# A change to a kernel

A Trainium2 kernel in raw Bass. Each change is traced through the code before it is run; then its result is given, and at the end why.

## The inputs

From the reference program:

~~~python
kernel_name = 'mk_recurrent_d1_jaxref_r8_69c168'
~~~

The reference program's inputs, by name, type and shape:

~~~text
L0_attn_x: float32 [8, 256, 128]
L0_attn_Wq: float32 [128, 128]
L0_attn_Wk: float32 [128, 128]
L0_attn_Wv: float32 [128, 128]
L0_attn_Wp: float32 [128, 128]
L0_attn_bp: float32 [128]
L0_attn_conv_w: float32 [128, 3]
L0_attn_conv_b: float32 [128]
L0_ffn_Wqkv: float32 [6, 128, 3072]
L0_ffn_q_scale: float32 [6, 64]
L0_ffn_k_scale: float32 [6, 64]
L0_ffn_Wo: float32 [6, 1024, 128]
L0_ffn_ln_g: float32 [6, 128]
L0_ffn_ln_b: float32 [6, 128]
L0_ffn_W1: float32 [6, 128, 682]
L0_ffn_b1: float32 [6, 682]
L0_ffn_W2: float32 [6, 341, 128]
L0_ffn_b2: float32 [6, 128]
~~~

## The kernel

This version passes the check below. Parts that the changes do not touch are left out, as marked.

~~~python
from contextlib import ExitStack
import numpy as np
import concourse.bass as bass
from concourse import mybir
F32 = mybir.dt.float32
F32R = mybir.dt.float32r
BF16 = mybir.dt.bfloat16
ALU = mybir.AluOpType
ACT = mybir.ActivationFunctionType
AX = mybir.AxisListType.X
P = 128
BATCHES, TOKENS, DIM = 8, 256, 128
DEPTH, HEADS, HEAD, WINDOW = 6, 16, 64, 32
INNER = HEADS * HEAD
FF = DIM * 4 * 2 // 3
QK_SCALE = 8.0
ALL = BATCHES * TOKENS
TILES = TOKENS // P
OCTET = 8 * HEAD
PAIRS = OCTET // P
CHUNKS = INNER // P
UNITS = 4
STEPS = DEPTH * BATCHES
LAG = 3
SLICES = 8
SLICE = 3 * INNER // SLICES
FF_ROWS = [min(P, FF - P * i) for i in range((FF + P - 1) // P)]
FF_N = len(FF_ROWS)
MASKED = -1.0e30
SQ_SCALE = 2.0 ** 16
LN_EPS = 1e-5
LINEAR_HEAD = DIM // HEADS
PRE_DVE = ["center", "var", "newton_a", "newton_b", "rstd", "xn", "keep", "q_neg", "k_neg", "v_copy",
           "conv_mid", "conv_left", "conv_right", "q_feat", "k_feat", "kv_state", "k_state", "den",
           "den_inv", "attn", "mix"]
PRE_ACT = ["square", "ln", "rsqrt", "q_exp", "k_exp", "out"]
PRE_PE = ["mean", "var", "qkv", "state", "read", "out"]
def build(nc, x, wq, wk, wv, wp, bp, conv_w, conv_b, wqkv, q_scale, k_scale, wo, ln_g, ln_b, w1, b1, w2, b2,
          rotary, masks, eye, head_block, out):
    with ExitStack() as ctx:
        def sb(name, shape, dt=F32):
            return ctx.enter_context(nc.sbuf_tensor(name, shape, dt))
        def bank(name):
            return ctx.enter_context(nc.psum_tensor(name, [P, 512], F32))
        def sem(name):
            return ctx.enter_context(nc.semaphore(name))
        x_in = sb("x_in", [P, ALL])
        x_run = sb("x_run", [P, ALL])
        s_out = sb("s_out", [P, ALL])
        w_hi = sb("w_hi", [P, 2 * 3 * INNER], F32R)
        w_lo = sb("w_lo", [P, 2 * 3 * INNER], F32R)
        w_raw = sb("w_raw", [P, 2 * SLICE])
# ... lines 53 to 58 left out
        table = sb("table", [P, DEPTH * 4 * TILES * HEAD])
# ... lines 60 to 63 left out
        xs_hi = sb("xs_hi", [P, TOKENS], F32R)
        xs_lo = sb("xs_lo", [P, TOKENS], F32R)
# ... lines 66 to 86 left out
        xs = sb("xs", [P, TOKENS])
# ... lines 88 to 97 left out
        qsc = attn_t[:, 6:8, :].rearrange("p a b -> p (a b)")
        ksc = prob[:, 0, 0:DEPTH * HEAD]
        rot_sb = squares[:, 0, 0:4 * TILES * HEAD]
        mask_f = qk[:, 0].rearrange("p a b -> p (a b)")
        ps_q, ps_k, ps_v, ps_qs, ps_tk, ps_po, ps_a, ps_f = (
            bank(n) for n in ("ps_q", "ps_k", "ps_v", "ps_qs", "ps_tk", "ps_po", "ps_a", "ps_f"))
        x_loaded, consts_loaded, raw_loaded, out_stored = sem("x_loaded"), sem("consts_loaded"), sem("raw_loaded"), sem("out_stored")
        wo_loaded, w1_loaded, w2_loaded, ln_loaded = (sem("wo_loaded_0"), sem("wo_loaded_1")), sem("w1_loaded"), sem("w2_loaded"), sem("ln_loaded")
        v_shifted = [sem(f"v_shifted_{j}") for j in range(UNITS)]
        pool_ready, zeros_ready = sem("pool_ready"), sem("zeros_ready")
        consts_ready, w_split, w_rounded = sem("consts_ready"), sem("w_split"), sem("w_rounded")
        pre_pe, pre_act, pre_dve = sem("pre_pe"), sem("pre_act"), sem("pre_dve")
        x_ready, xs_rounded, xs_ready = sem("x_ready"), sem("xs_rounded"), sem("xs_ready")
        q_done, k_done, v_done = sem("q_done"), sem("k_done"), sem("v_done")
        tq_done, tk_done, pt_done, s_done, o_done = sem("tq_done"), sem("tk_done"), sem("pt_done"), sem("s_done"), sem("o_done")
        wo_half_done, wo_done, mean_done, var_done, ff1_done, ff2_done = sem("wo_half_done"), sem("wo_done"), sem("mean_done"), sem("var_done"), sem("ff1_done"), sem("ff2_done")
        q_squared, k_squared, v_copied, q_turned, k_turned, p_turned, exp_done, attn_copied = (
            sem(n) for n in ("q_squared", "k_squared", "v_copied", "q_turned", "k_turned", "p_turned", "exp_done", "attn_copied"))
        ssq_logged, rn_started, ln_squared, ln_logged, ln_started, ff1_copied, gelu_done, silu_exp = (
            sem(n) for n in ("ssq_logged", "rn_started", "ln_squared", "ln_logged", "ln_started", "ff1_copied", "gelu_done", "silu_exp"))
        q_scaled, k_scaled, ssq_done, ssq_clamped, rn_step, rnorm_done = (
            sem(n) for n in ("q_scaled", "k_scaled", "ssq_done", "ssq_clamped", "rn_step", "rnorm_done"))
# ... lines 120 to 124 left out
        CONSTS = 16 * 16
        def live(u):
            return not isinstance(u, int) or 0 <= u < UNITS * STEPS
        def live_batch(m):
            return not isinstance(m, int) or 0 <= m < STEPS
        def wait(eng, s, value):
            if not isinstance(value, int) or value > 0:
                eng.wait_ge(s, value)
        def columns(m):
            if isinstance(m, int):
                return slice(m % BATCHES * TOKENS, m % BATCHES * TOKENS + TOKENS)
            return bass.ds(m % BATCHES * TOKENS, TOKENS)
        def span(start, size):
            return slice(start, start + size) if isinstance(start, int) else bass.ds(start, size)
        def iterations(eng, body):
            for n in range(LAG):
                body(n)
            with eng.Fori(LAG, STEPS) as n:
                body(n)
            for n in range(STEPS, STEPS + LAG):
                body(n)
        silu_e = squares[:].rearrange("p a b -> p (a b)")
        def silu_at(n, j):
            if not isinstance(n, int) or n < STEPS:
                return []
            slot = UNITS * (n - STEPS) + j
            if 1 <= slot < BATCHES:
                return [slot - 1]
            return [BATCHES - 1] if slot == UNITS * (LAG - 1) + 2 else []
        block = ctx.enter_context(nc.Block())
        @block.sync
        def _(sp):
            for b in range(BATCHES):
                sp.dma_start(x_in[:, columns(b)], x[:, columns(b)]).then_inc(x_loaded, 16)
            for dst, src in ((rot_sb, rotary), (qsc[:, 0:DEPTH * HEAD], q_scale.partition_broadcast(P)),
                             (ksc, k_scale.partition_broadcast(P)), (wqt, wq), (wkvt[:, 0:P], wk),
                             (wkvt[:, P:2 * P], wv), (wpt, wp), (bp_sb, bp), (conv_sb, conv_w), (convb_sb, conv_b),
                             (block_sb, head_block), (ident[:], eye), (mask_f, masks)):
                sp.dma_start(dst, src).then_inc(consts_loaded, 16)
            def load_slice(k):
                half = k % 2 * SLICE
                if isinstance(k, int):
                    wait(sp, raw_loaded, 16 * k)
                    wait(sp, w_split, k - 1)
                else:
                    sp.wait_ge(w_split, k)
                sp.dma_start(w_raw[:, span(half, SLICE)],
                             wqkv[k] if isinstance(k, int) else wqkv[bass.ds(k, 1)].rearrange("a p c -> (a p) c")
                             ).then_inc(raw_loaded, 16)
            def layer_of(t, l):
                return t[l] if isinstance(l, int) else t[bass.ds(l, 1)].rearrange("a p c -> (a p) c")
            def load_wo(l, h):
                wait(sp, (wo_half_done, wo_done)[h], BATCHES * l)
                cols = slice(h * CHUNKS // 2 * DIM, (h + 1) * CHUNKS // 2 * DIM)
                sp.dma_start(wo_sb[:].rearrange("p c d -> p (c d)")[:, cols],
                             (wo[l] if isinstance(l, int) else layer_of(wo, l))[:, cols]).then_inc(wo_loaded[h], 16)
            def load_ln(l):
                wait(sp, xn_ready, BATCHES * l)
                sp.dma_start(ln_sb[:, 0:1], layer_of(ln_g, l)).then_inc(ln_loaded, 16)
                sp.dma_start(ln_sb[:, 1:2], layer_of(ln_b, l)).then_inc(ln_loaded, 16)
            def load_w1(l):
                wait(sp, ff1_copied, FF_N * BATCHES * l)
                sp.dma_start(w1_sb[:], layer_of(w1, l)).then_inc(w1_loaded, 16)
                sp.dma_start(b1_sb[:], layer_of(b1, l)).then_inc(w1_loaded, 16)
            def load_w2(l):
                if not isinstance(l, int) or l > 0:
                    sp.wait_ge(x_ready, BATCHES + BATCHES * l)
                sp.dma_start(w2_sb[:].rearrange("p c d -> p (c d)"), layer_of(w2, l)).then_inc(w2_loaded, 16)
                sp.dma_start(b2_sb[:], layer_of(b2, l)).then_inc(w2_loaded, 16)
            def shift_v(n, j):
                wait(sp, v_copied, UNITS * n + j + 1)
                sp.dma_start(v_back[WINDOW:P, j, :], v_own[0:P - WINDOW, j, :]).then_inc(v_shifted[j], 16)
                if j % 2:
                    sp.dma_start(v_back[0:WINDOW, j, :], v_own[P - WINDOW:P, j - 1, :]).then_inc(v_shifted[j], 16)
# ... lines 199 to 204 left out
            for k in range(2, SLICES):
                load_slice(k)
            def body(n, b=3, l=0, slices=True):
                if slices:
                    load_slice(n + SLICES)
                for j in range(UNITS):
                    shift_v(n, j)
                    if b == 0 and j >= 2:
                        load_wo(l, j - 2)
                    if b == 1 and j == 3:
                        load_ln(l)
                    if b == 2 and j == 0:
                        load_w1(l)
                    if b == 2 and j == 2:
                        load_w2(l)
# ... lines 220 to 235 left out
            for b in range(BATCHES):
                wait(sp, final, b + 1)
                sp.dma_start(out[:, columns(b)], s_out[:, columns(b)]).then_inc(out_stored, 16)
            sp.wait_ge(out_stored, 16 * BATCHES)
        @block.gpsimd
        def _(pool):
            nc.gpsimd.memset(q_bd[:], 0.0)
            nc.gpsimd.memset(p_bd[:], 0.0)
            nc.gpsimd.memset(k_t[:, :, :, 0:WINDOW], 0.0)
            nc.gpsimd.memset(v_back[0:WINDOW, 0:UNITS:2, :], 0.0)
            nc.gpsimd.memset(ff_a[:], 0.0)
            nc.gpsimd.memset(ff_g[:], 0.0).then_inc(zeros_ready, 1)
            def heads(t):
                return t.rearrange("p (h d) -> p h d", d=HEAD)
            def add_halves(u, s):
                for i, scaled, added in ((0, q_scaled, q_added), (1, k_scaled, k_added)):
                    pool.wait_ge(scaled, u + 1)
                    nc.gpsimd.tensor_tensor(qk[:, s, i, :], qk[:, s, i, :], qk_rot[:, s, i, :],
                                            ALU.add).then_inc(added, 1)
            def normalise(u, s):
                pool.wait_ge(rnorm_done, u + 1)
                for i, added, normed in ((0, q_added, q_normed), (1, k_added, k_normed)):
                    pool.wait_ge(added, u + 1)
                    nc.gpsimd.tensor_tensor(heads(qk[:, s, i, :]), heads(qk[:, s, i, :]),
                                            rnorm[:, s, 8 * i:8 * i + 8].unsqueeze(2).to_broadcast([P, 8, HEAD]),
                                            ALU.mult).then_inc(normed, 1)
            def divide(u, s):
                pool.wait_ge(inv_done, u + 1)
                nc.gpsimd.tensor_tensor(heads(prob[:, s, :]), heads(prob[:, s, :]),
                                        row_inv[:, s, :].unsqueeze(2).to_broadcast([P, 8, HEAD]),
                                        ALU.mult).then_inc(p_normed, 1)
            def ff_gate(m):
                pool.wait_ge(gelu_done, m + 1)
                nc.gpsimd.tensor_tensor(ff_a[:], ff_a[:], ff_g[:], ALU.mult).then_inc(ff_mixed, 1)
            def body(n):
                for j in range(UNITS):
                    u = UNITS * n + j
                    if live(u - 2):
                        divide(u - 2, j % 2)
                    if live(u):
                        add_halves(u, j % 2)
                    if j == 1 and live_batch(n - 3):
                        ff_gate(n - 3)
                    if live(u):
                        normalise(u, j % 2)
            iterations(pool, body)
        @block.tensor
        def _(pe):
            def mm(o, lhs, rhs, start, stop, **kw):
                return nc.tensor.matmul(o, lhs, rhs, start=start, stop=stop, **kw)
            pe.wait_ge(x_loaded, 16 * BATCHES)
            pe.wait_ge(consts_ready, 1)
            pe.wait_ge(pool_ready, 1)
            with pe.Fori(0, BATCHES) as b:
                def dve(step):
                    pe.wait_ge(pre_dve, b * len(PRE_DVE) + PRE_DVE.index(step) + 1)
                def act(step, ago=0):
                    pe.wait_ge(pre_act, b * len(PRE_ACT) + PRE_ACT.index(step) + 1)
                xn_b = pre[:, 0:TOKENS]
                mm(ps_q[:, 0:TOKENS], mean_w[:], x_in[:, columns(b)], True, True).then_inc(pre_pe, 1)
                act("square")
                mm(ps_k[:, 0:TOKENS], mean_w[:], pre[:, 512:768], True, True).then_inc(pre_pe, 1)
                dve("xn")
                mm(ps_qs[:, 0:TOKENS], wqt, xn_b, True, True)
                for t in range(TILES):
                    last = mm(ps_tk[:, 256 * t:256 * t + 256], pre[:, P * t:P * t + P], wkvt, True, True)
                last.then_inc(pre_pe, 1)
                dve("k_feat")
                kf = pre[:, 1024:1280]
# ... lines 305 to 307 left out
                for t in range(TILES):
                    last = mm(ps_v[:, P:2 * P], kf[:, P * t:P * t + P], ones, t == 0, t == TILES - 1)
                last.then_inc(pre_pe, 1)
                dve("k_state")
                qf = pre[:, 768:1024]
                mm(ps_a[:, 0:TOKENS], lnt[:, 0, 0:P], qf, True, True)
                mm(ps_a[:, TOKENS:2 * TOKENS], lnt[:, 1, 0:P], qf, True, True).then_inc(pre_pe, 1)
                dve("mix")
                mm(ps_f[:, 0:TOKENS], wpt, lnt[:, 5, :], True, True).then_inc(pre_pe, 1)
                act("out")
            def turn_qk(u, i, s):
                ps, normed, read, done = ((ps_qs, q_normed, sub_done, tq_done), (ps_tk, k_normed, k_turned, tk_done))[i]
                wait(pe, read, u)
                pe.wait_ge(normed, u + 1)
                for c in range(PAIRS):
                    last = nc.tensor.transpose(ps[:, P * c:P * c + P], qk[:, s, i, P * c:P * c + P], ident[:])
                last.then_inc(done, 1)
            def turn_p(u, s):
                wait(pe, attn_copied, u)
                pe.wait_ge(p_normed, u + 1)
                for c in range(PAIRS):
                    last = nc.tensor.transpose(ps_po[:, P * c:P * c + P], prob[:, s, P * c:P * c + P], ident[:])
                last.then_inc(pt_done, 1)
            def project(n, j, i, ps, free, done):
                u = UNITS * n + j
                octet, tile = j // 2, j % 2
                if j == 0 and i == 0:
                    pe.wait_ge(xs_ready, n + 1)
                    pe.wait_ge(w_split, n // BATCHES * SLICES + SLICES)
                wait(pe, free, u)
                toks = slice(P * tile, P * tile + P)
                cols = span(n // BATCHES % 2 * (3 * INNER) + i * INNER + octet * OCTET, OCTET)
                mm(ps[:], xs_hi[:, toks], w_hi[:, cols], True, False)
                mm(ps[:], xs_hi[:, toks], w_lo[:, cols], False, False)
                mm(ps[:], xs_lo[:, toks], w_hi[:, cols], False, True).then_inc(done, 1)
            def scores(u, j, s):
                octet, tile = j // 2, j % 2
                pe.wait_ge(q_turned, u + 1)
                pe.wait_ge(k_turned, u + 1)
                mm(ps_qs[:], ident_b[:], mask_b[:, tile, :], True, True)
                for odd in range(2):
                    for c in range(PAIRS):
                        for half in range(2):
                            w = 2 * half + odd
                            g = 2 * c + half
                            last = mm(ps_qs[64 * odd:64 * odd + 64, 64 * g:64 * g + 64],
                                      q_bd[:, s, 4 * c + w].rearrange("p a b -> p (a b)"),
                                      k_t[:, octet, c, WINDOW * (4 * tile + w):WINDOW * (4 * tile + w) + 64],
                                      False, True, skip_group_check=True)
                last.then_inc(s_done, 1)
# ... lines 358 to 370 left out
            def out_projection(m, h):
                if h == 0:
                    wait(pe, mid_done, m)
                pe.wait_ge(attn_copied, UNITS * m + 2 * h + 2)
                pe.wait_ge(wo_loaded[h], m // BATCHES * 16 + 16)
                for c in range(CHUNKS // 2):
                    c += h * CHUNKS // 2
                    last = mm(ps_a[:, 0:TOKENS], wo_sb[:, c, :], attn_t[:, c, :], c == 0, c == CHUNKS - 1)
                last.then_inc((wo_half_done, wo_done)[h], 1)
            def ln_mean(m):
                pe.wait_ge(xs_shifted, 2 * m + 2)
                mm(ps_a[:, TOKENS:2 * TOKENS], mean_w[:], xs[:], True, True).then_inc(mean_done, 1)
            def ln_variance(m):
                pe.wait_ge(ln_squared, m + 1)
                wait(pe, ff1_copied, FF_N * m)
                mm(ps_f[:, 0:TOKENS], mean_w[:], lnt[:, 0, :], True, True).then_inc(var_done, 1)
            def ff_up(m, i):
                rows = FF_ROWS[i]
                if i == 0:
                    wait(pe, x_ready, BATCHES + m)
                    pe.wait_ge(xn_ready, m + 1)
                    pe.wait_ge(w1_loaded, m // BATCHES * 32 + 32)
                else:
                    pe.wait_ge(ff1_copied, FF_N * m + i)
                mm(ps_f[0:rows, 0:TOKENS], w1_sb[:, P * i:P * i + rows], xn[:], True, True)
                mm(ps_f[0:rows, TOKENS:2 * TOKENS], w1_sb[:, FF + P * i:FF + P * i + rows], xn[:], True, True
                   ).then_inc(ff1_done, 1)
            def ff_down(m):
                if live_batch(m + 1):
                    pe.wait_ge(var_ready, m + 2)
                pe.wait_ge(ff_mixed, m + 1)
                pe.wait_ge(w2_loaded, m // BATCHES * 32 + 32)
                for i, rows in enumerate(FF_ROWS):
                    last = mm(ps_f[:, 0:TOKENS], w2_sb[0:rows, i, :], ff_a[0:rows, i, :], i == 0, i == FF_N - 1)
                last.then_inc(ff2_done, 1)
            def body(n):
                for j in range(UNITS):
                    u = UNITS * n + j
                    for i, ps, free, done in ((0, ps_q, q_squared, q_done), (1, ps_k, k_squared, k_done)):
                        if live(u):
                            project(n, j, i, ps, free, done)
                        if live(u - 1):
                            turn_qk(u - 1, i, (j - 1) % 2)
                    if live(u):
                        project(n, j, 2, ps_v, v_copied, v_done)
                    if live(u - 1):
                        scores(u - 1, (j - 1) % UNITS, (j - 1) % 2)
                    if live(u - 2):
                        turn_p(u - 2, j % 2)
                    if j == 0 and live_batch(n - 3):
                        ff_up(n - 3, 2)
                    if j == 1 and live_batch(n - 1):
                        out_projection(n - 1, 0)
                    if j == 2 and live_batch(n - 2):
                        ff_up(n - 2, 0)
                    if j == 3 and live_batch(n - 1):
                        out_projection(n - 1, 1)
                    if live(u - 2):
                        values(u - 2, n if j >= 2 else n - 1, (j - 2) % UNITS, j % 2)
                    if j == 0 and live_batch(n - 2):
                        ln_variance(n - 2)
                    if j == 1 and live_batch(n - 3):
                        ff_down(n - 3)
                    if j == 2 and live_batch(n - 2):
                        ff_up(n - 2, 1)
                    if j == 3 and live_batch(n - 1):
                        ln_mean(n - 1)
            iterations(pe, body)
        @block.scalar
        def _(act):
            nc.scalar.preload_act_table_set("natural_log_exp_and_others")
            with act.Fori(0, BATCHES) as b:
                def dve(step):
                    act.wait_ge(pre_dve, b * len(PRE_DVE) + PRE_DVE.index(step) + 1)
                def own(step):
                    act.wait_ge(pre_act, b * len(PRE_ACT) + PRE_ACT.index(step) + 1)
# ... lines 447 to 459 left out
            def copy(o, i):
                return nc.scalar.copy(o, i)
            def squares_of(u, i, s):
                wait(act, ssq_done, 2 * (u - 2) + i + 1)
                act.wait_ge((q_scaled, k_scaled)[i], u + 1)
                nc.scalar.activation(squares[:, s, OCTET * i:OCTET * i + OCTET], (ps_q, ps_k)[i][:], ACT.Square
                                     ).then_inc((q_squared, k_squared)[i], 1)
            def keep_v(u, j):
                wait(act, o_done, u - 2)
                act.wait_ge(v_done, u + 1)
                copy(v_own[:, j, :], ps_v[:]).then_inc(v_copied, 1)
# ... lines 471 to 481 left out
            def keep_p(u, s):
                wait(act, o_done, u - 1)
                act.wait_ge(pt_done, u + 1)
                for h in range(2):
                    rows = slice(64 * h, 64 * h + 64)
                    last = copy(p_bd[rows, s, :, h, :], ps_po[rows, :].rearrange("p (g q) -> p g q", q=WINDOW))
                last.then_inc(p_turned, 1)
            def start_norms(u, s):
                act.wait_ge(ssq_clamped, u + 1)
                nc.scalar.activation(ssq_ln[:, s, :], ssq_c[:, s, :], ACT.Ln).then_inc(ssq_logged, 1)
                act.wait_ge(ssq_logged, u + 1)
                nc.scalar.activation(rn_0[:, s, :], ssq_ln[:, s, :], ACT.Exp, scale=-0.5).then_inc(rn_started, 1)
            def keep_attention(u, m, j):
                octet, tile = j // 2, j % 2
                wait(act, (wo_half_done, wo_done)[octet], m)
                act.wait_ge(o_done, u + 1)
                copy(attn_t[:, PAIRS * octet:PAIRS * octet + PAIRS, P * tile:P * tile + P],
                     ps_po[:].rearrange("p (c t) -> p c t", t=P)).then_inc(attn_copied, 1)
            def ln_square(m):
                act.wait_ge(centered, m + 1)
                nc.scalar.activation(lnt[:, 0, :], xc[:], ACT.Square).then_inc(ln_squared, 1)
            def ln_start(m):
                act.wait_ge(var_ready, m + 1)
                nc.scalar.activation(lnt[:, 2, :], lnt[:, 1, :], ACT.Ln, scale=-2.0).then_inc(ln_logged, 1)
                act.wait_ge(ln_logged, m + 1)
                nc.scalar.activation(lnt[:, 3, :], lnt[:, 2, :], ACT.Exp, scale=-0.5).then_inc(ln_started, 1)
            def ff_copy(m, i):
                rows = FF_ROWS[i]
                act.wait_ge(ff1_done, FF_N * m + i + 1)
                if i == 0:
                    wait(act, ff2_done, m)
                    act.wait_ge(w1_loaded, m // BATCHES * 32 + 32)
                nc.scalar.activation(ff_a[0:rows, i, :], ps_f[0:rows, 0:TOKENS], ACT.Identity,
                                     bias=b1_sb[0:rows, i:i + 1])
                nc.scalar.activation(ff_g[0:rows, i, :], ps_f[0:rows, TOKENS:2 * TOKENS], ACT.Identity,
                                     bias=b1_sb[0:rows, FF_N + i:FF_N + i + 1]).then_inc(ff1_copied, 1)
            def gelu(m):
                act.wait_ge(ff1_copied, FF_N * (m + 1))
                nc.scalar.activation(ff_g[:].rearrange("p a b -> p (a b)"),
                                     ff_g[:].rearrange("p a b -> p (a b)"), ACT.Gelu).then_inc(gelu_done, 1)
            def silu_start(b):
                act.wait_ge(x_ready, STEPS + b + 1)
                nc.scalar.activation(silu_e[:, columns(b)], x_run[:, columns(b)],
                                     ACT.Exp, scale=-1.0).then_inc(silu_exp, 1)
            def body(n):
                for j in range(UNITS):
                    u = UNITS * n + j
                    if j == 3 and live_batch(n - 2):
                        ff_copy(n - 2, 1)
                    if live(u - 1):
                        keep_turned(u - 1, (j - 1) % UNITS, (j - 1) % 2)
                    if live(u):
                        squares_of(u, 0, j % 2)
                        squares_of(u, 1, j % 2)
                    if j == 0 and live_batch(n - 2):
                        ln_square(n - 2)
                    if j == 1 and live_batch(n - 3):
                        nc.scalar.preload_act_table_set("natural_log_exp_and_others")
                    if live(u - 2):
                        keep_p(u - 2, j % 2)
                    if live(u):
                        start_norms(u, j % 2)
                    if j == 0 and live_batch(n - 3):
                        ff_copy(n - 3, 2)
                    if j == 1 and live_batch(n - 2):
                        ln_start(n - 2)
                    if j == 2 and live_batch(n - 2):
                        ff_copy(n - 2, 0)
                    if live(u - 1):
                        act.wait_ge(sub_done, u)
                        nc.scalar.activation(prob[:, (j - 1) % 2, :], prob[:, (j - 1) % 2, :], ACT.Exp,
                                             scale=QK_SCALE).then_inc(exp_done, 1)
                    if live(u):
                        keep_v(u, j)
                    if live(u - 2):
                        keep_attention(u - 2, n if j >= 2 else n - 1, (j - 2) % UNITS)
                    if j == 0 and live_batch(n - 3):
                        gelu(n - 3)
                    for b in silu_at(n, j):
                        silu_start(b)
            iterations(act, body)
        @block.vector
        def _(dve):
            V = nc.vector
            V.memset(mean_w[:], 1.0 / P)
            V.memset(ones, 1.0)
            V.memset(xs_hi[64:P, 0:1].bitcast(F32), 0.0)
            V.memset(xs_lo[64:P, 0:1].bitcast(F32), 0.0)
            V.memset(xs[64:P, 0:1], 0.0).then_inc(pool_ready, 1)
            dve.wait_ge(consts_loaded, 16 * 13)
            V.tensor_copy(ident_b[:], ident[:])
            V.tensor_copy(mask_b[:].rearrange("p a b -> p (a b)"), mask_f).then_inc(consts_ready, 1)
            for l in range(DEPTH):
                for i in range(4):
                    sc = (qsc if i < 2 else ksc)[:, HEAD * l:HEAD * l + HEAD]
                    sc = sc.rearrange("p (a c) -> p a c", a=2)
                    if i % 2:
                        sc = sc[:, ::-1, :]
                    at = (4 * l + i) * TILES * HEAD
                    for t in range(TILES):
                        last = V.tensor_tensor(
                            table[:, at + HEAD * t:at + HEAD * t + HEAD].rearrange("p (a c) -> p a c", a=2),
                            rot_sb[:, (TILES * i + t) * HEAD:(TILES * i + t + 1) * HEAD].rearrange("p (a c) -> p a c", a=2),
                            sc, ALU.mult)
            last.then_inc(consts_ready, 1)
            def split_slice(k):
                raw = w_raw[:, span(k % 2 * SLICE, SLICE)]
                to = span(k % (2 * SLICES) * SLICE, SLICE)
                dve.wait_ge(raw_loaded, k * 16 + 16)
                V.tensor_copy(w_hi[:, to], raw).then_inc(w_rounded, 1)
                dve.wait_ge(w_rounded, k + 1)
                V.tensor_tensor(w_lo[:, to], raw, w_hi[:, to].bitcast(F32), ALU.subtract).then_inc(w_split, 1)
            for k in range(SLICES):
                split_slice(k)
            dve.wait_ge(x_loaded, 16 * BATCHES)
            with dve.Fori(0, BATCHES) as b:
                def step(name, ins):
                    ins.then_inc(pre_dve, 1)
                def own(name):
                    dve.wait_ge(pre_dve, b * len(PRE_DVE) + PRE_DVE.index(name) + 1)
                def pe(name):
                    dve.wait_ge(pre_pe, b * len(PRE_PE) + PRE_PE.index(name) + 1)
                def act(name):
                    dve.wait_ge(pre_act, b * len(PRE_ACT) + PRE_ACT.index(name) + 1)
# ... lines 606 to 609 left out
                def tiled(t):
                    return t.rearrange("p (t c) -> p t c", t=TILES)
# ... lines 612 to 658 left out
                own("attn")
                own("conv_right")
                step("mix", V.tensor_tensor(lnt[:, 5, :], lnt[:, 3, :], mix, ALU.add))
                dve.wait_ge(pre_act, (b + 1) * len(PRE_ACT))
            V.sem_inc(x_ready, BATCHES)
            def heads(t):
                return t.rearrange("p (h d) -> p h d", d=HEAD)
            def halves(t):
                return t.rearrange("p (h a c) -> p h a c", a=2, c=HEAD // 2)
            def round_x(n):
                dve.wait_ge(x_ready, n + 1)
                wait(dve, v_done, UNITS * n)
                b = n % BATCHES * TOKENS
                low, high = slice(0, TOKENS), slice(1, TOKENS)
                V.tensor_copy(xs_hi[0:64, low], x_run[0:64, span(b, TOKENS)])
                V.tensor_copy(xs_hi[64:P, high], x_run[64:P, span(b, TOKENS - 1)]).then_inc(xs_rounded, 1)
                dve.wait_ge(xs_rounded, n + 1)
                V.tensor_tensor(xs_lo[0:64, low], x_run[0:64, span(b, TOKENS)], xs_hi[0:64, low].bitcast(F32), ALU.subtract)
                V.tensor_tensor(xs_lo[64:P, high], x_run[64:P, span(b, TOKENS - 1)],
                                xs_hi[64:P, high].bitcast(F32), ALU.subtract).then_inc(xs_ready, 1)
            def rotate(n, j):
                u = UNITS * n + j
                s = j % 2
                tile = j % 2
                wait(dve, tk_done, u - 1)
                for i, ps, done, scaled, added in ((0, ps_q, q_done, q_scaled, q_added),
                                                   (1, ps_k, k_done, k_scaled, k_added)):
                    wait(dve, added, u - 1)
                    dve.wait_ge(done, u + 1)
                    at = n // BATCHES * (4 * TILES * HEAD) + (2 * i * TILES + tile) * HEAD
                    cos = table[:, span(at, HEAD)]
                    sin = table[:, span(at + TILES * HEAD, HEAD)]
                    V.tensor_tensor(heads(qk[:, s, i, :]), heads(ps[:]),
                                    cos.unsqueeze(1).to_broadcast([P, 8, HEAD]), ALU.mult)
                    V.tensor_tensor(halves(qk_rot[:, s, i, :]), halves(ps[:])[:, :, ::-1, :],
                                    sin.rearrange("p (a c) -> p a c", a=2).unsqueeze(1).to_broadcast([P, 8, 2, HEAD // 2]),
                                    ALU.mult).then_inc(scaled, 1)
            def sum_squares(u, i, s):
                dve.wait_ge((q_squared, k_squared)[i], u + 1)
                V.tensor_reduce(ssq[:, s, 8 * i:8 * i + 8], heads(squares[:, s, OCTET * i:OCTET * i + OCTET]), AX,
                                ALU.add).then_inc(ssq_done, 1)
            def clamp(u, s):
                dve.wait_ge(ssq_done, 2 * u + 2)
                V.tensor_scalar(ssq_c[:, s, :], ssq[:, s, :], 1e-24, SQ_SCALE, ALU.max, ALU.mult).then_inc(ssq_clamped, 1)
            def newton(u, s):
                dve.wait_ge(rn_started, u + 1)
                wait(dve, k_normed, u - 1)
                V.scalar_tensor_tensor(out=rn_a[:, s, :], in0=ssq_c[:, s, :], scalar=-0.5, in1=rn_0[:, s, :],
                                       op0=ALU.mult, op1=ALU.mult).then_inc(rn_step, 1)
                dve.wait_ge(rn_step, 2 * u + 1)
                V.tensor_tensor(rn_b[:, s, :], rn_a[:, s, :], rn_0[:, s, :], ALU.mult).then_inc(rn_step, 1)
                dve.wait_ge(rn_step, 2 * u + 2)
                V.scalar_tensor_tensor(out=rnorm[:, s, :], in0=rn_b[:, s, :], scalar=1.5, in1=rn_0[:, s, :],
                                       op0=ALU.add, op1=ALU.mult).then_inc(rnorm_done, 1)
            def find_max(u, s):
                dve.wait_ge(s_done, u + 1)
                V.tensor_reduce(row_max[:, s, :], heads(ps_qs[:]), AX, ALU.max).then_inc(max_done, 1)
            def less_max(u, s):
                dve.wait_ge(max_done, u + 1)
                wait(dve, pt_done, u - 1)
                V.tensor_tensor(heads(prob[:, s, :]), heads(ps_qs[:]),
                                row_max[:, s, :].unsqueeze(2).to_broadcast([P, 8, HEAD]),
                                ALU.subtract).then_inc(sub_done, 1)
            def sums(u, s):
                dve.wait_ge(exp_done, u + 1)
                V.tensor_reduce(row_sum[:, s, :], heads(prob[:, s, :]), AX, ALU.add).then_inc(sum_done, 1)
                dve.wait_ge(sum_done, u + 1)
                wait(dve, p_normed, u - 1)
                V.reciprocal(row_inv[:, s, :], row_sum[:, s, :]).then_inc(inv_done, 1)
# ... lines 728 to 734 left out
            def keep_mid(m):
                V.tensor_tensor(x_mid[:, span(m % 2 * TOKENS, TOKENS)], x_run[:, columns(m)],
                                ps_a[:, 0:TOKENS], ALU.add).then_inc(mid_done, 1)
            def ln_center(m):
                dve.wait_ge(mean_done, m + 1)
                dve.wait_ge(xs_shifted, 2 * m + 2)
                V.tensor_tensor(xc[:], xs[:], ps_a[:, TOKENS:2 * TOKENS], ALU.subtract).then_inc(centered, 1)
            def ln_var(m):
                dve.wait_ge(var_done, m + 1)
                V.tensor_scalar(lnt[:, 1, :], ps_f[:, 0:TOKENS], LN_EPS, -0.5, ALU.add, ALU.mult).then_inc(var_ready, 1)
            def ln_refine(m):
                dve.wait_ge(ln_started, m + 1)
                r0 = lnt[:, 3, :]
                V.tensor_tensor(lnt[:, 4, :], lnt[:, 1, :], r0, ALU.mult).then_inc(ln_step, 1)
                V.tensor_tensor(xc[:], xc[:], r0, ALU.mult).then_inc(ln_step, 1)
                dve.wait_ge(ln_step, 4 * m + 1)
                V.tensor_tensor(lnt[:, 5, :], lnt[:, 4, :], r0, ALU.mult).then_inc(ln_step, 1)
            def ln_normalise(m):
                dve.wait_ge(ln_step, 4 * m + 3)
                V.scalar_tensor_tensor(out=lnt[:, 4, :], in0=lnt[:, 5, :], scalar=1.5, in1=xc[:],
                                       op0=ALU.add, op1=ALU.mult).then_inc(ln_step, 1)
            def ln_scale(m):
                dve.wait_ge(ln_step, 4 * m + 4)
                wait(dve, ff1_done, FF_N * m)
                dve.wait_ge(ln_loaded, m // BATCHES * 32 + 32)
                V.tensor_scalar(xn[:], lnt[:, 4, :], ln_sb[:, 0:1], ln_sb[:, 1:2], ALU.mult, ALU.add).then_inc(xn_ready, 1)
            def after_ff(m):
                dve.wait_ge(ff2_done, m + 1)
                dve.wait_ge(w2_loaded, m // BATCHES * 32 + 32)
                V.scalar_tensor_tensor(out=x_run[:, columns(m)], in0=ps_f[:, 0:TOKENS], scalar=b2_sb[:, 0:1],
                                       in1=x_mid[:, span(m % 2 * TOKENS, TOKENS)], op0=ALU.add, op1=ALU.add).then_inc(x_ready, 1)
            def silu(b):
                c = columns(b)
                e = silu_e[:, c]
                dve.wait_ge(silu_exp, b + 1)
                V.tensor_scalar(e, e, 1.0, None, ALU.add).then_inc(final_step, 1)
                dve.wait_ge(final_step, 4 * b + 1)
                V.reciprocal(e, e).then_inc(final_step, 1)
                dve.wait_ge(final_step, 4 * b + 2)
                V.tensor_tensor(e, e, x_run[:, c], ALU.mult).then_inc(final_step, 1)
                dve.wait_ge(final_step, 4 * b + 3)
                V.tensor_tensor(e, e, s_out[:, c], ALU.mult).then_inc(final_step, 1)
                dve.wait_ge(final_step, 4 * b + 4)
                V.tensor_tensor(s_out[:, c], e, x_in[:, c], ALU.add).then_inc(final, 1)
            def body(n, last_layer=False):
                split = n < (DEPTH - 1) * BATCHES if isinstance(n, int) else not last_layer
                for j in range(UNITS):
                    u = UNITS * n + j
                    if j == 0 and live_batch(n - 2):
                        ln_center(n - 2)
                    if live(u):
                        rotate(n, j)
                    if j == 0 and live_batch(n - 2):
                        keep_mid(n - 2)
                    if j == 1 and live_batch(n - 2):
                        ln_var(n - 2)
                    if j == 2 and live_batch(n - 2):
                        ln_normalise(n - 2)
                    if j == 2 and live_batch(n - 3):
                        after_ff(n - 3)
                    if j == 2 and live_batch(n - 2):
                        ln_scale(n - 2)
                    if j == 3 and live(UNITS * (n + 1)):
                        round_x(n + 1)
                    if live(u):
                        sum_squares(u, 0, j % 2)
                        sum_squares(u, 1, j % 2)
                    if live(u - 1):
                        find_max(u - 1, (j - 1) % 2)
                    if live(u):
                        clamp(u, j % 2)
                    if live(u - 1):
                        less_max(u - 1, (j - 1) % 2)
                    if live(u):
                        newton(u, j % 2)
                    if j == 1 and split:
                        wait(dve, v_done, UNITS * n)
                        split_slice(n + SLICES)
                    if j == 1 and live_batch(n - 2):
                        ln_refine(n - 2)
                    if j == 3 and live_batch(n - 1):
                        after_attention(n - 1)
                    if live(u - 1):
                        sums(u - 1, (j - 1) % 2)
                    for b in silu_at(n, j):
                        silu(b)
            round_x(0)
            dve.wait_ge(zeros_ready, 1)
            for n in range(LAG):
                body(n)
            with dve.Fori(LAG, (DEPTH - 1) * BATCHES) as n:
                body(n)
            with dve.Fori((DEPTH - 1) * BATCHES, STEPS - 1) as n:
                body(n, True)
            for n in range(STEPS - 1, STEPS + LAG):
                body(n)
def rotary_tables():
    f = np.float32
    half = np.arange(0, HEAD, 2, dtype=f)
    inv_freq = f(1.0) / np.power(f(10000.0), half / f(HEAD))
    t = np.arange(TOKENS, dtype=f)
    freqs = t[:, None] * inv_freq[None, :]
    base = (half + f(0.4 * HEAD)) / f(1.4 * HEAD)
    power = (t - f(TOKENS // 2)) / f(WINDOW // 2)
    scale = np.power(base[None, :], power[:, None])
    cos, sin = np.cos(freqs), np.sin(freqs)
    both = []
    for sc in (scale, f(1.0) / scale):
        both.append(np.concatenate([cos * sc, cos * sc], -1))
        both.append(np.concatenate([-sin * sc, sin * sc], -1))
    tab = np.stack(both) * f(SQ_SCALE ** 0.5)
    return np.ascontiguousarray(tab.reshape(4, TILES, P, HEAD).transpose(2, 0, 1, 3).reshape(P, -1).astype(f))
# ... lines 847 to 849 left out
    seen = np.concatenate([k >= q, k <= q], 1)
# ... lines 851 to 854 left out
def kernel(**inputs):
# ... lines 856 to 858 left out
    def turned(w):
        return np.ascontiguousarray(w.T)
# ... lines 861 to 880 left out
    aps = [nc.dram_tensor("in_" + k, v.shape, mybir.dt.from_np(v.dtype), kind="ExternalInput").ap()
           for k, v in arrays.items()]
    out = nc.dram_tensor("out", (P, ALL), F32, kind="ExternalOutput").ap()
# ... lines 884 to 888 left out
~~~

## The check

Each version is built for the chip and then run in the instruction-level simulator with its race detector on. The run must end, and the outputs must be finite and agree with the reference within bounds. A version can fail by a data race, a semaphore race, a deadlock, NaN or inf, wrong values, a read of memory that it has not written, or a refusal by the build. The simulator fills memory that was never written with NaN and refuses most reads of bytes that still belong to an earlier tile.

## Change 1, to the kernel above

~~~diff
--- before.py
+++ after.py
@@ -104,9 +104,10 @@
         x_loaded, consts_loaded, raw_loaded, out_stored = sem("x_loaded"), sem("consts_loaded"), sem("raw_loaded"), sem("out_stored")
         wo_loaded, w1_loaded, w2_loaded, ln_loaded = (sem("wo_loaded_0"), sem("wo_loaded_1")), sem("w1_loaded"), sem("w2_loaded"), sem("ln_loaded")
         v_shifted = [sem(f"v_shifted_{j}") for j in range(UNITS)]
-        pool_ready, zeros_ready = sem("pool_ready"), sem("zeros_ready")
-        consts_ready, w_split, w_rounded = sem("consts_ready"), sem("w_split"), sem("w_rounded")
+        memset_done, zeros_ready = sem("memset_done"), sem("zeros_ready")
+        consts_ready, table_ready, w_split, w_rounded = sem("consts_ready"), sem("table_ready"), sem("w_split"), sem("w_rounded")
         pre_pe, pre_act, pre_dve = sem("pre_pe"), sem("pre_act"), sem("pre_dve")
+        pool_passed = sem("pool_passed")
         x_ready, xs_rounded, xs_ready = sem("x_ready"), sem("xs_rounded"), sem("xs_ready")
         q_done, k_done, v_done = sem("q_done"), sem("k_done"), sem("v_done")
         tq_done, tk_done, pt_done, s_done, o_done = sem("tq_done"), sem("tk_done"), sem("pt_done"), sem("s_done"), sem("o_done")
@@ -136,11 +137,18 @@
             return bass.ds(m % BATCHES * TOKENS, TOKENS)
         def span(start, size):
             return slice(start, start + size) if isinstance(start, int) else bass.ds(start, size)
-        def iterations(eng, body):
+        def iterations(eng, body, last_layer_differs=False):
             for n in range(LAG):
                 body(n)
-            with eng.Fori(LAG, STEPS) as n:
-                body(n)
+            if last_layer_differs:
+                with eng.Fori(LAG, (DEPTH - 1) * BATCHES) as n:
+                    body(n)
+                with eng.Fori((DEPTH - 1) * BATCHES, STEPS - 1) as n:
+                    body(n, True)
+                body(STEPS - 1)
+            else:
+                with eng.Fori(LAG, STEPS) as n:
+                    body(n)
             for n in range(STEPS, STEPS + LAG):
                 body(n)
         silu_e = squares[:].rearrange("p a b -> p (a b)")
@@ -245,6 +253,33 @@
             nc.gpsimd.memset(v_back[0:WINDOW, 0:UNITS:2, :], 0.0)
             nc.gpsimd.memset(ff_a[:], 0.0)
             nc.gpsimd.memset(ff_g[:], 0.0).then_inc(zeros_ready, 1)
+            pool.wait_ge(consts_loaded, 16 * 13)
+            for l in range(DEPTH):
+                for i in range(4):
+                    sc = (qsc if i < 2 else ksc)[:, HEAD * l:HEAD * l + HEAD]
+                    sc = sc.rearrange("p (a c) -> p a c", a=2)
+                    if i % 2:
+                        sc = sc[:, ::-1, :]
+                    at = (4 * l + i) * TILES * HEAD
+                    for t in range(TILES):
+                        last = nc.gpsimd.tensor_tensor(
+                            table[:, at + HEAD * t:at + HEAD * t + HEAD].rearrange("p (a c) -> p a c", a=2),
+                            rot_sb[:, (TILES * i + t) * HEAD:(TILES * i + t + 1) * HEAD].rearrange("p (a c) -> p a c", a=2),
+                            sc, ALU.mult)
+            last.then_inc(table_ready, 1)
+            def passed():
+                nc.gpsimd.sem_inc(pool_passed, 1)
+            def split_slice(k):
+                raw = w_raw[:, span(k % 2 * SLICE, SLICE)]
+                to = span(k % (2 * SLICES) * SLICE, SLICE)
+                pool.wait_ge(raw_loaded, k * 16 + 16)
+                passed()
+                nc.gpsimd.tensor_copy(w_hi[:, to], raw).then_inc(w_rounded, 1)
+                pool.wait_ge(w_rounded, k + 1)
+                passed()
+                nc.gpsimd.tensor_tensor(w_lo[:, to], raw, w_hi[:, to].bitcast(F32), ALU.subtract).then_inc(w_split, 1)
+            for k in range(SLICES):
+                split_slice(k)
             def heads(t):
                 return t.rearrange("p (h d) -> p h d", d=HEAD)
             def add_halves(u, s):
@@ -267,7 +302,8 @@
             def ff_gate(m):
                 pool.wait_ge(gelu_done, m + 1)
                 nc.gpsimd.tensor_tensor(ff_a[:], ff_a[:], ff_g[:], ALU.mult).then_inc(ff_mixed, 1)
-            def body(n):
+            def body(n, last_layer=False):
+                split = n < (DEPTH - 1) * BATCHES if isinstance(n, int) else not last_layer
                 for j in range(UNITS):
                     u = UNITS * n + j
                     if live(u - 2):
@@ -276,16 +312,19 @@
                         add_halves(u, j % 2)
                     if j == 1 and live_batch(n - 3):
                         ff_gate(n - 3)
+                    if j == 2 and split:
+                        wait(pool, v_done, UNITS * n)
+                        split_slice(n + SLICES)
                     if live(u):
                         normalise(u, j % 2)
-            iterations(pool, body)
+            iterations(pool, body, last_layer_differs=True)
         @block.tensor
         def _(pe):
             def mm(o, lhs, rhs, start, stop, **kw):
                 return nc.tensor.matmul(o, lhs, rhs, start=start, stop=stop, **kw)
             pe.wait_ge(x_loaded, 16 * BATCHES)
             pe.wait_ge(consts_ready, 1)
-            pe.wait_ge(pool_ready, 1)
+            pe.wait_ge(memset_done, 1)
             with pe.Fori(0, BATCHES) as b:
                 def dve(step):
                     pe.wait_ge(pre_dve, b * len(PRE_DVE) + PRE_DVE.index(step) + 1)
@@ -413,14 +452,14 @@
                             turn_qk(u - 1, i, (j - 1) % 2)
                     if live(u):
                         project(n, j, 2, ps_v, v_copied, v_done)
+                    if live(u - 2):
+                        turn_p(u - 2, j % 2)
+                    if j == 1 and live_batch(n - 1):
+                        out_projection(n - 1, 0)
                     if live(u - 1):
                         scores(u - 1, (j - 1) % UNITS, (j - 1) % 2)
-                    if live(u - 2):
-                        turn_p(u - 2, j % 2)
                     if j == 0 and live_batch(n - 3):
                         ff_up(n - 3, 2)
-                    if j == 1 and live_batch(n - 1):
-                        out_projection(n - 1, 0)
                     if j == 2 and live_batch(n - 2):
                         ff_up(n - 2, 0)
                     if j == 3 and live_batch(n - 1):
@@ -535,18 +574,18 @@
                         squares_of(u, 1, j % 2)
                     if j == 0 and live_batch(n - 2):
                         ln_square(n - 2)
+                    if live(u - 2):
+                        keep_p(u - 2, j % 2)
+                    if j == 0 and live_batch(n - 3):
+                        ff_copy(n - 3, 2)
                     if j == 1 and live_batch(n - 3):
                         nc.scalar.preload_act_table_set("natural_log_exp_and_others")
-                    if live(u - 2):
-                        keep_p(u - 2, j % 2)
+                    if j == 2 and live_batch(n - 2):
+                        ff_copy(n - 2, 0)
                     if live(u):
                         start_norms(u, j % 2)
-                    if j == 0 and live_batch(n - 3):
-                        ff_copy(n - 3, 2)
                     if j == 1 and live_batch(n - 2):
                         ln_start(n - 2)
-                    if j == 2 and live_batch(n - 2):
-                        ff_copy(n - 2, 0)
                     if live(u - 1):
                         act.wait_ge(sub_done, u)
                         nc.scalar.activation(prob[:, (j - 1) % 2, :], prob[:, (j - 1) % 2, :], ACT.Exp,
@@ -567,32 +606,10 @@
             V.memset(ones, 1.0)
             V.memset(xs_hi[64:P, 0:1].bitcast(F32), 0.0)
             V.memset(xs_lo[64:P, 0:1].bitcast(F32), 0.0)
-            V.memset(xs[64:P, 0:1], 0.0).then_inc(pool_ready, 1)
+            V.memset(xs[64:P, 0:1], 0.0).then_inc(memset_done, 1)
             dve.wait_ge(consts_loaded, 16 * 13)
             V.tensor_copy(ident_b[:], ident[:])
             V.tensor_copy(mask_b[:].rearrange("p a b -> p (a b)"), mask_f).then_inc(consts_ready, 1)
-            for l in range(DEPTH):
-                for i in range(4):
-                    sc = (qsc if i < 2 else ksc)[:, HEAD * l:HEAD * l + HEAD]
-                    sc = sc.rearrange("p (a c) -> p a c", a=2)
-                    if i % 2:
-                        sc = sc[:, ::-1, :]
-                    at = (4 * l + i) * TILES * HEAD
-                    for t in range(TILES):
-                        last = V.tensor_tensor(
-                            table[:, at + HEAD * t:at + HEAD * t + HEAD].rearrange("p (a c) -> p a c", a=2),
-                            rot_sb[:, (TILES * i + t) * HEAD:(TILES * i + t + 1) * HEAD].rearrange("p (a c) -> p a c", a=2),
-                            sc, ALU.mult)
-            last.then_inc(consts_ready, 1)
-            def split_slice(k):
-                raw = w_raw[:, span(k % 2 * SLICE, SLICE)]
-                to = span(k % (2 * SLICES) * SLICE, SLICE)
-                dve.wait_ge(raw_loaded, k * 16 + 16)
-                V.tensor_copy(w_hi[:, to], raw).then_inc(w_rounded, 1)
-                dve.wait_ge(w_rounded, k + 1)
-                V.tensor_tensor(w_lo[:, to], raw, w_hi[:, to].bitcast(F32), ALU.subtract).then_inc(w_split, 1)
-            for k in range(SLICES):
-                split_slice(k)
             dve.wait_ge(x_loaded, 16 * BATCHES)
             with dve.Fori(0, BATCHES) as b:
                 def step(name, ins):
@@ -776,8 +793,7 @@
                 V.tensor_tensor(e, e, s_out[:, c], ALU.mult).then_inc(final_step, 1)
                 dve.wait_ge(final_step, 4 * b + 4)
                 V.tensor_tensor(s_out[:, c], e, x_in[:, c], ALU.add).then_inc(final, 1)
-            def body(n, last_layer=False):
-                split = n < (DEPTH - 1) * BATCHES if isinstance(n, int) else not last_layer
+            def body(n):
                 for j in range(UNITS):
                     u = UNITS * n + j
                     if j == 0 and live_batch(n - 2):
@@ -807,9 +823,6 @@
                         less_max(u - 1, (j - 1) % 2)
                     if live(u):
                         newton(u, j % 2)
-                    if j == 1 and split:
-                        wait(dve, v_done, UNITS * n)
-                        split_slice(n + SLICES)
                     if j == 1 and live_batch(n - 2):
                         ln_refine(n - 2)
                     if j == 3 and live_batch(n - 1):
@@ -820,14 +833,8 @@
                         silu(b)
             round_x(0)
             dve.wait_ge(zeros_ready, 1)
-            for n in range(LAG):
-                body(n)
-            with dve.Fori(LAG, (DEPTH - 1) * BATCHES) as n:
-                body(n)
-            with dve.Fori((DEPTH - 1) * BATCHES, STEPS - 1) as n:
-                body(n, True)
-            for n in range(STEPS - 1, STEPS + LAG):
-                body(n)
+            dve.wait_ge(table_ready, 1)
+            iterations(dve, body)
 def rotary_tables():
     f = np.float32
     half = np.arange(0, HEAD, 2, dtype=f)
~~~

### Trace

1. The hunks, in order.
- Semaphores: `pool_ready` becomes `memset_done`; `table_ready` and `pool_passed` are new.
- `iterations` gains `last_layer_differs`; the default is one `Fori(LAG, STEPS)`.
- Pool gains the `table` build (reads `rot_sb`, `qsc`, `ksc`), `passed()`, and `split_slice` (reads `w_raw`, writes `w_hi`, `w_lo`).
- Pool's body splits at `j == 2`.
- PE waits on `memset_done`.
- PE puts `turn_p(u-2)` (`ps_po`) and `out_projection(n-1, 0)` (`ps_a`) before `scores(u-1)` (`ps_qs`).
- ACT moves `ff_copy(.., 2)` and `ff_copy(.., 0)` (`ps_f`) before `start_norms`; the table preload shifts.
- DVE loses the table build and the splits, waits `table_ready`, and uses `iterations(dve, body)`.

2. Names. The DVE memset increments `memset_done` once and PE waits for 1. `table_ready` is incremented by the last Pool table product and DVE waits for 1. `consts_ready` now reaches 1 instead of 2; the only printed wait is `pe.wait_ge(consts_ready, 1)`. A wait for 2 in an omitted line cannot be excluded, but none is printed. `pool_passed` has no waiter, so its 96 increments (2 × 48) can satisfy nothing wrongly.

3. Do the table inputs survive until Pool has read them? Pool waits `consts_loaded` for 16·13 = 208, all 13 loads. `rot_sb` lies in `squares`; ACT writes it in `squares_of` after `q_scaled`, which DVE increments only in `rotate`, after `dve.wait_ge(table_ready, 1)`. `ksc` lies in `prob`, written by `less_max` on DVE, later still. `qsc` lies in `attn_t[:, 6:8]`, written by `keep_attention` after `o_done`, which depends on the same chain. The pre-phase now overlaps the build, and the definition of `pre` is omitted; printed lines show it touching only `pre`, `lnt` and its own operands. An alias there is unknown and not guessed at.

4. Are the table's readers ordered? `rotate` reads `table` on DVE after `table_ready`. The table products are issued in order on one Pool queue, and each core works on its own 16 partitions. The Trainium skill's GPSIMD page says an instruction completes when all eight cores have signalled. Each core runs its share of earlier products before the last one, so the last increment covers them.

5. Operands on Pool. All of `table`, `rot_sb`, `w_raw`, `w_hi` and `w_lo` are SBUF, so the ban on PSUM for this engine is respected. The reversed view `sc[:, ::-1, :]` is a negative step along the free dimension, partitions still from dim 0. `tensor_copy` to F32R and the subtract mirror the DVE instructions; the Trainium skill does not say anything about F32R rounding on Pool, so a small doubt remains.

6. Split order. Start: SP issues slice k after `raw_loaded` 16k and `w_split` k-1. Slice 2 reuses half 0 and needs `w_split` 1, slice 0 finished. Pool waits `raw_loaded` 16k+16, copies, waits `w_rounded` k+1, subtracts. One load is in flight at a time, so partial DMA counts do not mix.
- n=0: Pool splits slice 8 into columns 8·384 = 3072 on, the other half of `w_hi`; no reader yet.
- n=8: slice 16 goes to column 0, last read by layer 0, whose last unit is 31. The wait is `v_done` 32, and v is PE's last projection of that unit; matmuls complete in order. Closed.
- n=39: slice 47, the last. n=40..46 take `body(n, True)`, n=47 is an int not below 40: no split. 8 + 40 = 48 slices, equal to the loads.

7. Can the split stall for ever? Pool at body n, j=2 needs slice n+8. SP issues it at the start of its body n, after `w_split` n+8, which Pool's body n-1 supplies, and after `shift_v(n-1, 3)`, which needs `v_copied` 4n. ACT's `keep_v(4n-1)` needs Pool only through body n-1. SP's other waits in body n-1, such as `load_w2` at `x_ready` 8+8l in n=8l+2, are met by DVE's `after_ff(8l-1)` at j=2 of that body. That in turn needs Pool's `ff_gate` at j=1, before the split. No cycle. PE's first layer-1 projection at n=8 needs `w_split` 16, supplied by Pool n=7, j=2.

8. PE reorder. `turn_p(u-2)` waits `p_normed` u-1 and `attn_copied` u-2. Does `p_normed` need `scores(u-1)`? Pool's `divide(u-2)` needs `inv_done` from DVE's `sums(u-2)` in iteration u-1; DVE meets `find_max(u-1)` only in iteration u. So no. `out_projection(n-1, 0)` at j=1 waits `mid_done` n-1, from `keep_mid(n-2)` at DVE body n, j=0, placed before its `find_max`; and `attn_copied` 4n-2, already below the 4n-1 that `turn_p(4n-1)` waited for. `ps_a`, `ps_po` and `ps_qs` are separate banks, and `scores` keeps its `q_turned`/`k_turned` waits. The bank handoff for `ps_qs` remains `sub_done` in `turn_qk`. The body of `values` is omitted but stays after both.

9. ACT reorder. At j=0, `ff_copy(n-3, 2)` waits `ff1_done` 3(n-3)+3, from `ff_up(n-3, 2)` after `scores(u-1)`. Those scores need `keep_turned(u-1)`, earlier on ACT, and not `start_norms(u)`. At j=2, `ff_copy(n-2, 0)` needs `ff_up(n-2, 0)`, hence `xn_ready` n-1 and `x_ready` 8+n-2. DVE supplies both at j=2 before `sum_squares(u)`, needing `ln_start(n-2)` from ACT j=1 and `ff_down(n-3)` from PE j=1. Neither needs `start_norms` of this unit. The table preload at j=1 still precedes that unit's Ln; Gelu remains at the end of j=0, after its Ln and Exp.

10. DVE's loop. Formerly n=47 was a Python int, so `live(UNITS * (n + 1))` was false and `round_x(48)` was skipped. Now `Fori(LAG, STEPS)` includes 47 with a symbolic n, and `live` returns true. So `round_x(48)` runs. Does it hang or spoil data?
- `x_ready` 49: 8 at first plus one per `after_ff`; `after_ff(40)` gives 49, at n=43. Met.
- `v_done` 192: unit 191's v projection, PE body 47, j=3, the same distance as for any middle n. PE reaches it needing DVE only through `rotate` and work before this point, plus iteration 190. Met.
- `xs_rounded` 49 is incremented by its own copy.
- It reads `x_run` columns 0 to 255, last written by `after_ff(40)`, and rewrites `xs_hi`/`xs_lo`, whose last reader has finished by `v_done` 192. `xs_ready` becomes 49; no wait exceeds 48.
The extra trip is waste, not damage. `after_ff(m)` for 45..47 stays in the int tail, as does `silu_at`.

11. Waits removed with DVE's split. The removed `wait(dve, v_done, UNITS * n)` guarded only the weights; `round_x` keeps its own `v_done` wait. The other DVE instructions have their own semaphores.

12. Weighing. No printed line leads to a failure. The riskiest new access is `round_x(48)`, closed by `wait(dve, v_done, UNITS * n)` at 192 with no later reader. The table build overlapping the pre-phase comes next, closed for the main loop by `dve.wait_ge(table_ready, 1)`, with a residual doubt over omitted aliases, which would give a data race. The forecast is a pass.

Verdict before the run: it passes the check (chance of passing: 80 in 100).

### Result

The version passed the check.

## Why change 1 passed

A near version failed with a data race:

~~~text
RaceCondition: Serialization hazard (Pool instruction with Q7 core 4 reading SBUF partitions 64-79 then Pool instruction with Q7 core 0 reading SBUF partitions 64-79): the earlier instruction is Pool instruction #75 and engine Pool is only synchronized with Pool instructions through #74 when the current instruction issues; two Q7 cores both reading, or both writing, the same 16 SBUF partitions at the same time can corrupt data and hang the Pool engine (seen on trn2 hardware). Make the Pool engine wait for the earlier instruction's completion before it issues the current one.
Earlier instruction:
[cut]
~~~

From that version to this one:

~~~diff
--- before.py
+++ after.py
@@ -281,17 +281,4 @@
             for k in range(SLICES):
                 split_slice(k)
-            def round_x(n):
-                pool.wait_ge(x_ready, n + 1)
-                wait(pool, v_done, UNITS * n)
-                passed()
-                b = n % BATCHES * TOKENS
-                low, high = slice(0, TOKENS), slice(1, TOKENS)
-                nc.gpsimd.tensor_copy(xs_hi[0:64, low], x_run[0:64, span(b, TOKENS)])
-                nc.gpsimd.tensor_copy(xs_hi[64:P, high], x_run[64:P, span(b, TOKENS - 1)]).then_inc(xs_rounded, 1)
-                pool.wait_ge(xs_rounded, n + 1)
-                passed()
-                nc.gpsimd.tensor_tensor(xs_lo[0:64, low], x_run[0:64, span(b, TOKENS)], xs_hi[0:64, low].bitcast(F32), ALU.subtract)
-                nc.gpsimd.tensor_tensor(xs_lo[64:P, high], x_run[64:P, span(b, TOKENS - 1)],
-                                xs_hi[64:P, high].bitcast(F32), ALU.subtract).then_inc(xs_ready, 1)
             def heads(t):
                 return t.rearrange("p (h d) -> p h d", d=HEAD)
@@ -329,9 +316,6 @@
                         wait(pool, v_done, UNITS * n)
                         split_slice(n + SLICES)
-                    if j == 3 and live(UNITS * (n + 1)):
-                        round_x(n + 1)
                     if live(u):
                         normalise(u, j % 2)
-            round_x(0)
             iterations(pool, body, last_layer_differs=True)
         @block.tensor
@@ -699,4 +683,15 @@
             def halves(t):
                 return t.rearrange("p (h a c) -> p h a c", a=2, c=HEAD // 2)
+            def round_x(n):
+                dve.wait_ge(x_ready, n + 1)
+                wait(dve, v_done, UNITS * n)
+                b = n % BATCHES * TOKENS
+                low, high = slice(0, TOKENS), slice(1, TOKENS)
+                V.tensor_copy(xs_hi[0:64, low], x_run[0:64, span(b, TOKENS)])
+                V.tensor_copy(xs_hi[64:P, high], x_run[64:P, span(b, TOKENS - 1)]).then_inc(xs_rounded, 1)
+                dve.wait_ge(xs_rounded, n + 1)
+                V.tensor_tensor(xs_lo[0:64, low], x_run[0:64, span(b, TOKENS)], xs_hi[0:64, low].bitcast(F32), ALU.subtract)
+                V.tensor_tensor(xs_lo[64:P, high], x_run[64:P, span(b, TOKENS - 1)],
+                                xs_hi[64:P, high].bitcast(F32), ALU.subtract).then_inc(xs_ready, 1)
             def rotate(n, j):
                 u = UNITS * n + j
@@ -816,4 +811,6 @@
                     if j == 2 and live_batch(n - 2):
                         ln_scale(n - 2)
+                    if j == 3 and live(UNITS * (n + 1)):
+                        round_x(n + 1)
                     if live(u):
                         sum_squares(u, 0, j % 2)
@@ -835,4 +832,5 @@
                     for b in silu_at(n, j):
                         silu(b)
+            round_x(0)
             dve.wait_ge(zeros_ready, 1)
             dve.wait_ge(table_ready, 1)
~~~

In the printed Pool code every compute instruction starts at partition 0: the memsets, the `table` products, both instructions of `split_slice`, and the adds and multiplies of `body`. Since Q7 cores are counted from an operand's start partition, core k then always owns the same 16 partitions, so consecutive Pool instructions cannot put two cores on one group. The near version below shows that moving work to Pool can break at this point.

The near version also ran `round_x` on Pool. There `nc.gpsimd.tensor_copy(xs_hi[64:P, high], x_run[64:P, span(b, TOKENS - 1)])` starts at 64, so core 0 reads 64-79, while a full-height instruction has core 4 there. The message reports exactly this, with synchronization through #74 and the earlier instruction being #75. The pair is likely the last `w_lo` subtract of `split_slice(7)` and this copy in `round_x(0)`: `pool.wait_ge(w_rounded, k + 1)` covers the copy before the subtract, and nothing printed makes Pool wait for that `w_split`. The `xs_hi[0:64, low]` copy does not reach 64-79.

The passing version keeps `round_x` on DVE as `V.tensor_copy` and `V.tensor_tensor`, so no Pool operand starts at 64. The message supplies the deciding hazard. The simulator pass does not settle chip behaviour.

The trace in hindsight. Steps 6 to 10 carry the ordering: 48 slices, no wait cycle, and the extra `round_x(48)` with its waits for 49 and 192 met. The deciding risk was only brushed: step 4 says each core works on its own 16 partitions, but no step checks the start partitions on Pool, and step 12 names `round_x(48)` as the riskiest access instead. The pass is therefore forecast without closing the risk that the near version shows.

Step 3 left aliases of `pre` open and step 5 left F32R on Pool open; the result settles both for the simulator's check only. Step 2's left-out waits on `consts_ready` caused no failure in the run. Step 8 leaned on the position of `values`, whose body is left out.

To carry over. When work moves to Pool, compare the start partitions of its neighbouring instructions: a different start shifts which Q7 core owns a 16-partition group, and then a wait on the earlier instruction's completion is needed.
